# Two masked graph-attention layers with layer norms and seven-product block matmuls

A Trainium2 kernel in Tile, and a series of changes to it. Each change is traced through the code, then its result is given.

The kernel handles 128 graphs as 64 groups of two, and each step(s) advances several groups by one pipeline stage: layer 0 projections for group s, layer 0 scores for s - 1, and layer 1 work for older groups. TensorE multiplies into eight PSUM banks, four in the rotating pool ps_mm and four under the ps_st tags a, f, a0 and f0. ScalarE does the exponentials and many copies, VectorE the masks, reductions and PSUM adds, GpSimd the block sums and the softmax scaling. The weight products use a seven-product block scheme, so weight_sums, weight_sums_0 and weight_sums_out each overwrite one quarter of a weight and fill side buffers such as wsqk, for w1 and wo1 after the transposing parts in setup have written that weight. The framework derives all semaphores from the accesses in code order, and a tag's slot passes on when every accessor of its old tile is done.

## The inputs

The reference program's inputs, by name, type and shape:

~~~text
x: float32 [128, 128, 512]
adj: bool [128, 128, 128]
L0_gnn_Wq: float32 [512, 256]
L0_gnn_Wk: float32 [512, 256]
L0_gnn_Wv: float32 [512, 256]
L0_gnn_Wo: float32 [256, 512]
L0_gnn_bo: float32 [512]
L1_gnn_gamma: float32 [512]
L1_gnn_beta: float32 [512]
L1_gnn_w_qkv: float32 [1536, 512]
L1_gnn_w_out: float32 [512, 512]
L1_gnn_b_out: float32 [512]
~~~

## The kernel

This version passes the check below.

~~~python
from contextlib import ExitStack
import numpy as np
import concourse.bass as bass
import concourse.tile as tile
from concourse import mybir
from concourse._compat import with_exitstack
from concourse.masks import make_identity
F32 = mybir.dt.float32
U8 = mybir.dt.uint8
AF = mybir.ActivationFunctionType
ALU = mybir.AluOpType
AX = mybir.AxisListType
PSUM = bass.MemoryType.PSUM
P = 128
D = 64
G = 2
EPS = 1e-5
NEG0 = -float(np.finfo(np.float32).max)
NEG1 = -1e9
SCALE = D ** -0.5
@with_exitstack
def kernel_body(ctx: ExitStack, tc: tile.TileContext, x, adj, wq, wk, wv, wo, bo,
                            gamma, beta, w_qkv, w_out, b_out, out):
    nc = tc.nc
    B, N, E = x.shape
    KC = E // P
    NG = B // G
    T = G * N
    INNER = (wq.shape[1], w_out.shape[1])
    HEADS = (INNER[0] // D, INNER[1] // D)
    const = ctx.enter_context(tc.tile_pool(name="const", bufs=1))
    one = ctx.enter_context(tc.tile_pool(name="one", bufs=1))
    two = ctx.enter_context(tc.tile_pool(name="two", bufs=2))
    three = ctx.enter_context(tc.tile_pool(name="three", bufs=3))
    six = ctx.enter_context(tc.tile_pool(name="six", bufs=6))
    dram = ctx.enter_context(tc.tile_pool(name="dram", bufs=2, space=bass.MemoryType.DRAM))
    ps_mm = ctx.enter_context(tc.tile_pool(name="ps_mm", bufs=4, space=PSUM))
    ps_st = ctx.enter_context(tc.tile_pool(name="ps_st", bufs=1, space=PSUM))
    ctx.enter_context(tc.manual_schedule())
    def mm_tile(name):
        return ps_mm.tile([P, 512], F32, tag="mm", name=name)
    later, latest = [], []
    def flush(what=later):
        while what:
            what.pop(0)()
    R, M = {}, {}
    spare = []
    def spare_rows(pool, tag, n):
        rows_n = pool.tile([P, n, E], F32, tag=tag, name=f"raw_{tag}_{len(spare)}")
        spare.extend(rows_n[:, i] for i in range(n))
    for i in range(4):
        spare_rows(six, "r", 2)
    for tag, n in (("qk1", 4), ("v1", 2), ("xT1", 2)):
        spare_rows(one, tag, n)
    def load(g):
        if g >= NG:
            return
        R[g] = six.tile([P, G, E], F32, tag="r", name=f"r_{g}")
        M[g] = six.tile([P, G, N], U8, tag="m", name=f"m_{g}")
        nc.sync.dma_start(R[g], x[g * G:(g + 1) * G].rearrange("b n e -> n b e"))
        nc.sync.dma_start(M[g], adj[g * G:(g + 1) * G].rearrange("b i j -> i b j"))
    R[0] = six.tile([P, G, E], F32, tag="r", name="r_0")
    M[0] = six.tile([P, G, N], U8, tag="m", name="m_0")
    for b in range(G):
        nc.sync.dma_start(R[0][:, b], x[b])
    ident = const.tile([P, P], F32, name="ident")
    make_identity(nc, ident)
    eye = const.tile([P, P], U8, name="eye")
    nc.vector.tensor_copy(eye, ident)
    mhalf = const.tile([P, 4], F32, name="mhalf")
    nc.gpsimd.memset(mhalf, -0.5)
    HF = INNER[0] // 2
    w0 = const.tile([P, KC, 2, 3, HF], F32, name="w0")
    ws0 = const.tile([P, 3, KC // 2, 3, HF], F32, name="ws0")
    for h in range(2):
        for i, w in enumerate((wq, wk, wv)):
            nc.sync.dma_start(w0[:, :, h, i, :], w[:, h * HF:(h + 1) * HF].rearrange("(c p) f -> p c f", p=P))
    nc.sync.dma_start(M[0], adj[:G].rearrange("b i j -> i b j"))
    load(1)
    wo0 = const.tile([P, INNER[0] // P, E], F32, name="wo0")
    nc.sync.dma_start(wo0, wo.rearrange("(c p) f -> p c f", p=P))
    bias0 = const.tile([P, E], F32, name="bias0")
    nc.sync.dma_start(bias0, bo[None, :].to_broadcast([P, E]))
    bias1 = const.tile([P, E], F32, name="bias1")
    w1 = const.tile([P, KC, 3 * INNER[1]], F32, name="w1")
    wo1 = const.tile([P, INNER[1] // P, E], F32, name="wo1")
    gb_raw = const.tile([2 * KC, P], F32, name="gb_raw")
    gb = const.tile([P, 2 * KC], F32, name="gb")
    setup = []
    def load_transposed(dst, src, name, scaled=0):
        rows, cols = src.shape
        raws = []
        for r in range(rows // P):
            raw = spare.pop(0)
            nc.sync.dma_start(raw, src[r * P:(r + 1) * P, :])
            raws.append(raw)
        def part(r):
            raw = raws[r]
            pt = mm_tile(f"{name}t_{r}")
            for c in range(cols // P):
                nc.tensor.transpose(pt[:, c * P:(c + 1) * P], raw[:, c * P:(c + 1) * P], ident)
            to = dst[:, :, r * P:(r + 1) * P]
            pt = pt.rearrange("p (c f) -> p c f", f=P)
            if r * P < scaled:
                nc.scalar.activation(to, pt, AF.Copy, scale=SCALE)
            elif r % 2:
                nc.scalar.copy(to, pt)
            else:
                nc.vector.tensor_copy(to, pt)
        setup.extend(lambda r=r: part(r) for r in range(rows // P))
    nc.sync.dma_start(gb_raw[:KC], gamma.rearrange("(c p) -> c p", p=P))
    nc.sync.dma_start(gb_raw[KC:], beta.rearrange("(c p) -> c p", p=P))
    def turn_gamma_beta():
        pt = mm_tile("gb_t")
        nc.tensor.transpose(pt[:, :2 * KC], gb_raw, ident[:2 * KC, :2 * KC])
        nc.vector.tensor_copy(gb, pt[:, :2 * KC])
    I1 = INNER[1]
    KH = KC // 2
    w1qk = w1[:, :, :2 * I1].rearrange("p c (t h f) -> p c t h f", t=2, h=2)
    w1v = w1[:, :, 2 * I1:].rearrange("p c (h f) -> p c h f", h=2)
    wsqk = const.tile([P, 3, KH, 2, I1 // 2], F32, name="wsqk")
    wsv = const.tile([P, 3, KH, I1 // 2], F32, name="wsv")
    def combine(eng, *sets):
        for n in range(4):
            for b11, b12, b21, b22, t2, t3, t4 in sets:
                o, a, b = ((b12, b12, b11), (t2, b22, b12), (t3, t2, b11), (t4, b21, t2))[n]
                eng.tensor_tensor(o, a, b, op=ALU.subtract)
    def weight_sums(w, ws):
        sets = []
        for c in range(KH):
            if w is w1qk:
                quarters = [w[:, d, :, h] for d in (c, KH + c) for h in range(2)]
            else:
                quarters = [w[:, d, h] for d in (c, KH + c) for h in range(2)]
            sets.append((*quarters, *(ws[:, i, c] for i in range(3))))
        combine(nc.vector, *sets)
    def weight_sums_0(eng, lo, hi):
        combine(eng, tuple(t.rearrange("p c t f -> p c (t f)") for t in (
            *(w0[:, c:c + KH, h, lo:hi] for c in (0, KH) for h in range(2)),
            *(ws0[:, i, :, lo:hi] for i in range(3)))))
    WSO = tuple(const.tile([P, 3, i // P // 2, E // 2], F32, name=f"wso{l}") for l, i in enumerate(INNER))
    def weight_sums_out(l):
        hk = INNER[l] // P // 2
        w = (wo0, wo1)[l]
        combine(nc.vector, (*(w[:, c:c + hk, h * E // 2:(h + 1) * E // 2] for c in (0, hk) for h in range(2)),
                            *(WSO[l][:, i] for i in range(3))))
    load_transposed(w1, w_qkv, "w_qkv", scaled=INNER[1])
    setup.append(turn_gamma_beta)
    load_transposed(wo1, w_out, "w_out")
    setup.append(setup.pop(-3))
    nc.sync.dma_start(bias1, b_out[None, :].to_broadcast([P, E]))
    WO = (wo0, wo1)
    RATIO, XT, QK, V, QKV = {}, {}, {}, {}, {}
    def put(t, name):
        scr = dram.tile(list(t.shape), F32, tag=name.split("_")[0], name=name)
        nc.sync.dma_start(scr, t)
        return scr
    def fetch(dst, scr):
        src = scr.rearrange("(a r) q x -> r q a x", r=32)
        for q in range(4):
            nc.sync.dma_start(dst[32 * q:32 * q + 32], src[:, q])
    SCR, RAW = {}, {}
    def turn(l, g):
        if not 0 <= g < NG:
            return
        t = one.tile([P, 4, G * KC * 32], F32, tag="turned", bufs=2, name=f"turned{l}_{g}")
        for b in range(G):
            nc.vector.transpose(t.rearrange("p a (b c i) -> p a b c i", b=G, c=KC)[:, :, b],
                                R[g][:, b].rearrange("p (c a i) -> p a c i", a=4, i=32))
        SCR[l] = put(t, f"scr{l}_{g}")
    def arrive(l, g):
        if not 0 <= g < NG:
            return
        RAW[l] = one.tile([P, 4, G, KC, 32], F32, tag="raw", name=f"raw{l}_{g}")
        fetch(RAW[l].rearrange("p a b c i -> p a (b c i)"), SCR[l])
    def transposed(g):
        xT = XT[0, g] = one.tile([P, KC, T], F32, tag="xT0", name=f"xT0_{g}")
        for b in range(G):
            pt = mm_tile(f"xt{g}_{b}")
            for c in range(KC):
                nc.tensor.transpose(pt[:, c * N:(c + 1) * N], R[g][:, b, c * P:(c + 1) * P], ident)
            (nc.scalar.copy, nc.vector.tensor_copy)[b](xT[:, :, b * N:(b + 1) * N],
                                                       pt.rearrange("p (c n) -> p c n", c=KC))
        if g > 0:
            sums(0, g)
    def in_order(g):
        if not 0 <= g < NG:
            return
        xT = XT[0, g] = one.tile([P, KC, T], F32, tag="xT0", name=f"xT0_{g}")
        for b in range(G):
            nc.scalar.copy(xT[:, :, b * N:(b + 1) * N].rearrange("p c (a j) -> p a c j", a=4),
                           RAW[0][:, :, b])
    def finish(g, half):
        if not 0 <= g < NG:
            return
        raw = RAW[1]
        if half == 0:
            XT[1, g] = one.tile([P, KC, T], F32, tag="xT1", name=f"xT1_{g}")
        xT = XT[1, g]
        for c in range(half * KH, (half + 1) * KH):
            nc.scalar.activation(xT[:, c, :].rearrange("p (b a j) -> p b a j", b=G, a=4),
                                 raw[:, :, :, c, :].rearrange("p a b j -> p b a j"),
                                 AF.Identity, bias=gb[:, KC + c:KC + c + 1], scale=gb[:, c:c + 1])
        if half == 1:
            sums(1, g)
    def finish_direct(g):
        xT = XT[1, g] = one.tile([P, KC, T], F32, tag="xT1", name=f"xT1_{g}")
        for b in range(G):
            pt = mm_tile(f"ht{g}_{b}")
            for c in range(KC):
                nc.tensor.transpose(pt[:, c * N:(c + 1) * N], R[g][:, b, c * P:(c + 1) * P], ident)
            for c in range(KC):
                o, i = xT[:, c, b * N:(b + 1) * N], pt[:, c * N:(c + 1) * N]
                scale, bias = gb[:, c:c + 1], gb[:, KC + c:KC + c + 1]
                if b == 0:
                    nc.scalar.activation(o, i, AF.Identity, bias=bias, scale=scale)
                else:
                    nc.vector.tensor_scalar(o, i, scale, bias, op0=ALU.mult, op1=ALU.add)
        sums(1, g)
    def sums(l, g):
        if not 0 <= g < NG:
            return
        xs = XS[l, g] = one.tile([P, 4, KH, N], F32, tag=f"xs{l}", name=f"xs{l}_{g}")
        halves_sums(xs, XT[l, g].rearrange("p (h c) (b n) -> p b h c n", h=2, b=2))
    def halves_sums(xs, a):
        s1, s2, s3, s4 = (xs[:, i] for i in range(4))
        for o, a0, a1, op in ((s1, a[:, 1, 0], a[:, 1, 1], ALU.add),
                              (s2, s1, a[:, 0, 0], ALU.subtract),
                              (s4, a[:, 0, 1], s2, ALU.subtract),
                              (s3, a[:, 0, 0], a[:, 1, 0], ALU.subtract)):
            nc.gpsimd.tensor_tensor(o, a0, a1, op=op)
    XS, ACC, EV = {}, {}, {}
    INTO = {1: ("a", True), 2: ("c", True), 6: ("a", False), 5: ("f", True), 7: ("a", False),
            4: ("a", False), 3: ("f", False)}
    def product(kind, g, i):
        if not 0 <= g < NG:
            return
        xT = XT[1, g].rearrange("p (h c) (b n) -> p b h c n", h=2, b=2)
        xs = XS[1, g]
        left = {1: xT[:, 0, 0], 2: xT[:, 0, 1], 3: xs[:, 3], 4: xT[:, 1, 1], 5: xs[:, 0],
                6: xs[:, 1], 7: xs[:, 2]}[i]
        w, ws = (w1qk, wsqk) if kind == "qk" else (w1v, wsv)
        def right(c):
            return {1: lambda: w[:, c, :, 0] if kind == "qk" else w[:, c, 0],
                    2: lambda: w[:, KH + c, :, 0] if kind == "qk" else w[:, KH + c, 0],
                    3: lambda: w[:, KH + c, :, 1] if kind == "qk" else w[:, KH + c, 1],
                    4: lambda: ws[:, 2, c], 5: lambda: w[:, c, :, 1] if kind == "qk" else w[:, c, 1],
                    6: lambda: ws[:, 0, c], 7: lambda: ws[:, 1, c]}[i]()
        which, first = INTO[i]
        if first and which == "c":
            ACC[kind, which] = mm_tile(f"{kind}{which}_{g}")
        elif first:
            ACC[kind, which] = ps_st.tile([P, 512], F32, tag=which, name=f"{kind}{which}_{g}")
        acc = ACC[kind, which]
        if kind == "qk":
            todo = [(acc[:, (t * 2 + j) * P:(t * 2 + j + 1) * P], right(c)[:, t, j * P:(j + 1) * P],
                     left[:, c], c) for t in range(2) for j in range(2) for c in range(KH)]
        else:
            todo = [(acc[:, :I1 // 2], left[:, c], right(c), c) for c in range(KH)]
        for n, (o, lhsT, rhs, c) in enumerate(todo):
            nc.tensor.matmul(o, lhsT, rhs, start=first and n == 0, stop=n == len(todo) - 1,
                             skip_group_check=True)
        taken(kind, g, i, acc)
    def taken(kind, g, i, acc):
        if i == 1:
            if kind == "qk":
                QK[1, g] = one.tile([P, 2 * I1 // P, T], F32, tag="qk1", name=f"qk1_{g}")
            else:
                V[1, g] = one.tile([P, G, I1], F32, tag="v1", name=f"v1_{g}")
        n = 512 if kind == "qk" else I1 // 2
        src = acc[:, :n]
        def whole(b, h):
            if kind == "qk":
                return QK[1, g].rearrange("p (t h j) n -> p t h j n", t=2, h=2)[:, :, h, :, b * N:(b + 1) * N]
            return V[1, g][:, b, h * n:(h + 1) * n]
        def like(ap, b, h):
            return ap.rearrange("p (t j n) -> p t j n", t=2, j=2) if kind == "qk" else ap
        if i in (1, 5, 6):
            e = one.tile([P, 512], F32, tag=f"e{i}", name=f"e{kind}{i}_{g}")[:, :n]
            EV[kind, i] = e
            nc.scalar.copy(e, src)
        elif i == 4:
            nc.scalar.copy(whole(1, 0), like(src, 1, 0))
        elif i in (2, 3, 7):
            b, h, e = {2: (0, 0, 1), 3: (0, 1, 6), 7: (1, 1, 5)}[i]
            nc.vector.tensor_add(whole(b, h), like(src, b, h), like(EV[kind, e], b, h))
    def product_0(g, *which):
        if not 0 <= g < NG:
            return
        xT = XT[0, g].rearrange("p (h c) (b n) -> p b h c n", h=2, b=2)
        xs = XS[0, g]
        for i in which:
            left = {1: xT[:, 0, 0], 2: xT[:, 0, 1], 3: xs[:, 3], 4: xT[:, 1, 1], 5: xs[:, 0],
                    6: xs[:, 1], 7: xs[:, 2]}[i]
            right = {1: w0[:, :KH, 0], 2: w0[:, KH:, 0], 3: w0[:, KH:, 1], 4: ws0[:, 2],
                     5: w0[:, :KH, 1], 6: ws0[:, 0], 7: ws0[:, 1]}[i]
            bank, first = INTO[i]
            if i == 1:
                QKV[g] = two.tile([P, G, 2, 3, P], F32, tag="qkv0", name=f"qkv0_{g}")
            if first and bank == "c":
                ACC[0, bank] = mm_tile(f"c0_{g}")
            elif first:
                ACC[0, bank] = ps_st.tile([P, 512], F32, tag=f"{bank}0", name=f"{bank}0_{g}")
            acc = ACC[0, bank]
            todo = [(t, c) for t in range(3) for c in range(KH)]
            for n, (t, c) in enumerate(todo):
                lhsT, rhs = (right[:, c, t], left[:, c]) if t < 2 else (left[:, c], right[:, c, t])
                nc.tensor.matmul(acc[:, t * P:(t + 1) * P], lhsT, rhs, start=first and n == 0,
                                 stop=n == len(todo) - 1, skip_group_check=True)
            src = acc[:, :3 * P]
            def whole(b, h):
                return QKV[g][:, b, h].rearrange("p t n -> p (t n)")
            if i in (1, 5, 6):
                EV[0, i] = one.tile([P, 512], F32, tag=f"e{i}", name=f"e0_{i}_{g}")[:, :3 * P]
                nc.scalar.copy(EV[0, i], src)
            elif i == 4:
                nc.scalar.copy(whole(1, 0), src)
            else:
                b, h, e = {2: (0, 0, 1), 3: (0, 1, 6), 7: (1, 1, 5)}[i]
                nc.vector.tensor_add(whole(b, h), src, EV[0, e])
    def plain_0(*what):
        xT = XT[0, 0]
        for kind, i in what:
            acc = mm_tile(f"plain_{kind}{i}")[:, :2 * P]
            for c in range(KC):
                lhsT, rhs = ((xT[:, c, i * N:(i + 1) * N], w0[:, c, :, 2]) if kind == 2 else
                             (w0[:, c, i, kind], xT[:, c]))
                nc.tensor.matmul(acc, lhsT, rhs, start=c == 0, stop=c == KC - 1)
            acc = acc.rearrange("p (x n) -> p x n", x=2)
            if kind == 0:
                nc.scalar.activation(QKV[0][:, :, i, 0], acc, AF.Copy, scale=SCALE)
            elif kind == 1:
                nc.vector.tensor_copy(QKV[0][:, :, i, 1], acc)
            else:
                nc.scalar.copy(QKV[0][:, i, :, 2], acc)
    def out_product(l, g, *which):
        if not 0 <= g < NG:
            return
        aT = AT[l, g]
        hk = INNER[l] // P // 2
        w, ws = WO[l], WSO[l]
        EH = E // 2
        for i in which:
            sums_at = {3: 3, 5: 0, 6: 1, 7: 2}
            left = (SO[l, g][:, sums_at[i]] if i in sums_at else
                    {1: aT[:, 0, :hk], 2: aT[:, 0, hk:], 4: aT[:, 1, hk:]}[i])
            right = {1: w[:, :hk, :EH], 2: w[:, hk:, :EH], 3: w[:, hk:, EH:], 4: ws[:, 2],
                     5: w[:, :hk, EH:], 6: ws[:, 0], 7: ws[:, 1]}[i]
            bank, first = INTO[i]
            if first and bank == "c":
                ACC["o", bank] = mm_tile(f"oc{l}_{g}")
            elif first:
                ACC["o", bank] = ps_st.tile([P, 512], F32, tag=(bank, f"{bank}0")[l == 1 or g >= NG - 2],
                                          name=f"o{bank}{l}_{g}")
            acc = ACC["o", bank][:, :EH]
            for c in range(hk):
                nc.tensor.matmul(acc, left[:, c], right[:, c], start=first and c == 0, stop=c == hk - 1,
                                 skip_group_check=True)
            b, h = {1: (0, 0), 2: (0, 0), 6: (0, 1), 3: (0, 1), 5: (1, 1), 7: (1, 1), 4: (1, 0)}[i]
            part = R[g][:, b, h * EH:(h + 1) * EH]
            nc.vector.tensor_add(part, acc, part)
    SM, TOTAL, NMAX, PT, AT, SO = {}, {}, {}, {}, {}, {}
    K0, K1 = HEADS[0] // 2, HEADS[1] // 2
    PARTS = (0, 1, 2)
    def group_of(s, part):
        g = s - (3 if part else 1)
        return g if 0 <= g < NG else None
    def scores(s):
        made = {}
        for part in PARTS:
            g = group_of(s, part)
            if g is None:
                continue
            if part == 1:
                ps = [ps_st.tile([P, 512], F32, tag=t, name=f"sc{part}_{g}_{t}") for t in ("a0", "f0")]
            else:
                ps = [mm_tile(f"sc{part}_{g}_{i}") for i in range(2)]
            ps = [x.rearrange("p (k n) -> p k n", n=N) for x in ps]
            if part == 0:
                for b in range(G):
                    for h in range(HEADS[0]):
                        r = slice((h % 2) * D, (h % 2 + 1) * D)
                        q_, k_ = (QKV[g][r, b, h // 2, i, :] for i in range(2))
                        nc.tensor.matmul(ps[h % 2][:, b * K0 + h // 2, :], q_, k_, start=True, stop=True)
            else:
                t = slice((part - 1) * N, part * N)
                for h in range(HEADS[1]):
                    r = slice((h % 2) * D, (h % 2 + 1) * D)
                    q_, k_ = (QK[1, g][r, i * K1 + h // 2, t] for i in range(2))
                    nc.tensor.matmul(ps[h % 2][:, h // 2, :], q_, k_, start=True, stop=True)
            made[part] = ps
        return made
    def with_self(g):
        if 0 <= g < NG:
            nc.vector.tensor_tensor(M[g], M[g], eye[:, None, :].to_broadcast([P, G, N]), op=ALU.max)
    def cleared(s, *parts):
        for part in parts:
            if group_of(s, part) is not None:
                sm = SM[part] = one.tile([P, 2, K1, N], F32, tag=f"sm{part}", name=f"sm{part}_{s}")
                nc.gpsimd.memset(sm, NEG1 if part else NEG0)
    def masked(made, s, *parts):
        for part in parts:
            g = group_of(s, part)
            if g is None:
                continue
            for i in range(2):
                if part == 0:
                    mask = M[g][:, :, None, :].to_broadcast([P, G, K0, N])
                    o, sc = (x.rearrange("p (b k) n -> p b k n", b=G) for x in (SM[0][:, i], made[0][i]))
                else:
                    mask = M[g][:, part - 1, None, :].to_broadcast([P, K1, N])
                    o, sc = SM[part][:, i], made[part][i]
                nc.vector.copy_predicated(o, mask, sc)
    def maxima(s, *parts):
        for part in parts:
            if group_of(s, part) is not None:
                NMAX[part] = one.tile([P, 2, K1], F32, tag=f"nmax{part}", name=f"nmax{part}_{s}")
                nc.vector.tensor_reduce(NMAX[part], SM[part], AX.X, ALU.max, negate=True)
                TOTAL[part] = one.tile([P, 2, K1], F32, tag=f"total{part}", name=f"total{part}_{s}")
    def exps(s, part, *halves):
        if group_of(s, part) is None:
            return
        sm, nmax, total = SM[part], NMAX[part], TOTAL[part]
        for i in halves:
            for k in range(K1):
                nc.scalar.activation(sm[:, i, k, :], sm[:, i, k, :], AF.Exp, bias=nmax[:, i, k:k + 1],
                                     accum_out=total[:, i, k:k + 1])
    def normalised(s, *parts):
        for part in parts:
            if group_of(s, part) is None:
                continue
            rec = one.tile([P, 2, K1], F32, tag=f"rec{part}", name=f"rec{part}_{s}")
            nc.vector.reciprocal(rec, TOTAL[part])
            nc.gpsimd.tensor_tensor(SM[part], SM[part], rec[:, :, :, None].to_broadcast([P, 2, K1, N]),
                                    op=ALU.mult)
    def turned_tile(s, part):
        pT = PT[group_of(s, part), part] = one.tile([P, 4, 2 * K1, 32], F32, tag=f"pT{part}",
                                                    name=f"pT{part}_{s}")
        return pT
    def blocks(s, *parts):
        for part in parts:
            if group_of(s, part) is not None:
                t = one.tile([P, 4, 2 * K1 * 32], F32, tag="turned", bufs=2, name=f"turnedp{part}_{s}")
                nc.vector.transpose(t.rearrange("p q (h r) -> p q h r", r=32),
                                    SM.pop(part).rearrange("p i k (q r) -> p q (i k) r", r=32))
                SCR["p", part] = put(t, f"scrp{part}_{s}")
    def probs_arrive(s, *parts):
        for part in parts:
            if group_of(s, part) is not None:
                fetch(turned_tile(s, part).rearrange("p a h i -> p a (h i)"), SCR.pop(("p", part)))
    def blocks_direct(s, *parts):
        for part in parts:
            if group_of(s, part) is None:
                continue
            sm, pT = SM.pop(part), turned_tile(s, part)
            for i in range(2):
                pt = mm_tile(f"pt{part}_{s}_{i}")
                for k in range(K1):
                    nc.tensor.transpose(pt[:, k * N:(k + 1) * N], sm[:, i, k, :], ident)
                (nc.scalar.copy, nc.vector.tensor_copy)[i](
                    pT[:, :, i * K1:(i + 1) * K1, :].rearrange("p a h r -> p h a r"),
                    pt.rearrange("p (h a r) -> p h a r", h=K1, a=4))
    def attend(s, *parts):
        for part in parts or PARTS:
            l = min(part, 1)
            g = s - (2, 4)[l]
            if not 0 <= g < NG:
                continue
            K = (K0, K1)[l]
            if part != 2:
                AT[l, g] = one.tile([P, G, K, N], F32, tag=f"aT{l}", name=f"aT{l}_{g}")
            pT = PT.pop((g, part))
            if part == 2:
                pm = mm_tile(f"av{part}_{g}")
            else:
                pm = ps_st.tile([P, 512], F32, tag="af"[part], name=f"av{part}_{g}")
            pm = pm.rearrange("p (k n) -> p k n", n=N)
            for b in range(G) if l == 0 else (part - 1,):
                for h in range(HEADS[l]):
                    i, kk = h % 2, h // 2
                    at = b * K0 + kk if l == 0 else kk
                    v = (QKV[g][:, b, kk, 2, i * D:(i + 1) * D] if l == 0
                         else V[1, g][:, b, h * D:(h + 1) * D])
                    nc.tensor.matmul(pm[i * D:(i + 1) * D, at, :].rearrange("p (a r) -> p a r", r=32), v,
                                     pT[:, :, i * K1 + at, :], start=True, stop=True)
            if l == 0:
                nc.scalar.copy(AT[l, g].rearrange("p b k n -> p (b k) n"), pm)
            else:
                nc.scalar.copy(AT[l, g][:, part - 1], pm)
    def out_sums(l, g):
        if not 0 <= g < NG:
            return
        K = HEADS[l] // 2
        so = SO[l, g] = one.tile([P, 4, K // 2, N], F32, tag=("so", "xs0")[l], name=f"so{l}_{g}")
        halves_sums(so, AT[l, g].rearrange("p b (h c) n -> p b h c n", h=2))
    def addend(l, g):
        if not 0 <= g < NG:
            return
        if l == 1:
            for b in range(G):
                nc.scalar.activation(R[g][:, b], R[g][:, b], AF.Copy, scale=RATIO[g][:, b:b + 1])
        nc.gpsimd.tensor_tensor(R[g], R[g], (bias0, bias1)[l][:, None, :].to_broadcast([P, G, E]),
                                op=ALU.add)
    MV = {}
    def stats(l, g, b):
        if not 0 <= g < NG:
            return
        if b == 0:
            MV[l, g] = two.tile([P, G, nc.vector.BN_AGGR_DIM], F32, tag="mv", name=f"mv{l}_{g}")
        st = three.tile([P, nc.vector.BN_STATS_DIM], F32, tag="st", name="st")
        nc.vector.bn_stats(st, R[g][:, b])
        nc.vector.bn_aggr(MV[l, g][:, b], st)
        if b == G - 1:
            roots(l, g)
    def power(l, g, var, n, plus, times=1.0):
        ve = two.tile([P, G], F32, tag=f"ve{n}", name=f"ve{l}{n}_{g}")
        nc.gpsimd.tensor_scalar(ve, var, times, plus, op0=ALU.mult, op1=ALU.add)
        root = two.tile([P, G], F32, tag=f"root{n}", name=f"root{l}{n}_{g}")
        nc.gpsimd.tensor_tensor(root, ve, mhalf[:, :G], op=ALU.pow)
        return ve, root
    def roots(l, g):
        mv = MV[l, g]
        if l == 0:
            ve1, root = power(l, g, mv[:, :, 1], 1, EPS * EPS, 1.0 + EPS)
        else:
            ve1, root = power(l, g, mv[:, :, 1], 1, EPS)
        shift = two.tile([P, G], F32, tag="shift", name=f"shift{l}_{g}")
        nc.gpsimd.tensor_tensor(shift, mv[:, :, 0], root, op=ALU.mult)
        nc.gpsimd.tensor_scalar_mul(shift, shift, -1.0)
        def ratios():
            ratio = RATIO[g] = three.tile([P, G], F32, tag="ratio", bufs=5, name=f"ratio_{g}")
            _, root0 = power(l, g, mv[:, :, 1], 0, EPS)
            nc.gpsimd.tensor_tensor(ratio, ve1, root, op=ALU.mult)
            nc.gpsimd.tensor_tensor(ratio, ratio, root0, op=ALU.mult)
        def norms():
            for b in range(G):
                nc.scalar.activation(R[g][:, b], R[g][:, b], AF.Identity, bias=shift[:, b:b + 1],
                                     scale=root[:, b:b + 1])
            if l == 1:
                nc.sync.dma_start(out[g * G:(g + 1) * G].rearrange("b n e -> n b e"), R[g])
        later.append(norms)
        if l == 0:
            latest.append(ratios)
    def whole_again():
        part = wo1[:, :K1 // 2, E // 2:]
        nc.vector.tensor_add(part, part, wo1[:, :K1 // 2, :E // 2])
    def out_plain(g, b, *steps):
        n = E // 2
        if 0 in steps:
            ACC["op", b] = ps_st.tile([P, 512], F32, tag=("a0", "f0")[b], name=f"op_{b}")
        acc = ACC["op", b]
        for i in steps:
            h = slice(i * n, (i + 1) * n)
            for c in range(K1):
                nc.tensor.matmul(acc[:, h], AT[1, g][:, b, c], wo1[:, c, h], start=i == 0 and c == 0,
                                 stop=c == K1 - 1, skip_group_check=True)
    def norm_plain(g, b):
        row = R[g][:, b]
        n = E // 2
        acc = ACC["op", b]
        st = two.tile([P, 2, nc.vector.BN_STATS_DIM], F32, tag="st_last", name=f"st_last{b}")
        for i in range(2):
            h = slice(i * n, (i + 1) * n)
            nc.vector.tensor_add(row[:, h], acc[:, h], row[:, h])
            nc.vector.bn_stats(st[:, i], row[:, h])
        mv = two.tile([P, nc.vector.BN_AGGR_DIM], F32, tag="mv", name=f"mv_last{b}")
        nc.vector.bn_aggr(mv, st)
        ve, root = (two.tile([P, 1], F32, tag=t, name=f"{t}_last{b}") for t in ("ve1", "root1"))
        nc.gpsimd.tensor_scalar(ve, mv[:, 1:2], 1.0, EPS, op0=ALU.mult, op1=ALU.add)
        nc.gpsimd.tensor_tensor(root, ve, mhalf[:, :1], op=ALU.pow)
        nc.vector.tensor_scalar(row, row, mv[:, 0:1], root, op0=ALU.subtract, op1=ALU.mult)
        nc.sync.dma_start(out[g * G + b], row)
    def v(g, *which):
        for i in which:
            product("v", g, i)
    def qk(g, *which):
        for i in which:
            product("qk", g, i)
    def prepare(n):
        for _ in range(min(n, len(setup))):
            setup.pop(0)()
    def opening():
        QKV[0] = two.tile([P, G, 2, 3, P], F32, tag="qkv0", name="qkv0_0")
        cleared(1, 0)
        transposed(0)
        plain_0((0, 0), (1, 0), (0, 1), (1, 1), (2, 0))
        for h in range(2):
            nc.scalar.activation(w0[:, :, h, 0, :], w0[:, :, h, 0, :], AF.Copy, scale=SCALE)
        weight_sums_0(nc.gpsimd, 0, 2)
        made = scores(1)
        plain_0((2, 1))
        masked(made, 1, 0)
        maxima(1, 0)
        transposed(1)
        weight_sums_0(nc.vector, 2, 3)
        exps(1, 0, 0)
        product_0(1, 1, 2)
        exps(1, 0, 1)
        prepare(2)
        load(2)
        normalised(1, 0)
        product_0(1, 6, 5)
        prepare(2)
        weight_sums_out(0)
        addend(0, 0)
        product_0(1, 7)
        blocks_direct(1, 0)
        cleared(2, 0)
        prepare(2)
        product_0(1, 3)
        prepare(4)
        product_0(1, 4)
        transposed(2)
    def step(s):
        direct = s in (2, 3)
        made = scores(s)
        load(s + 1)
        if s > 2:
            in_order(s)
            sums(0, s)
        masked(made, s, 0, 1, 2)
        attend(s)
        maxima(s, 0)
        if s > 3:
            maxima(s, 1)
        out_sums(0, s - 2)
        exps(s, 0, 0)
        product_0(s, 1)
        exps(s, 0, 1)
        out_product(0, s - 2, 1, 2, 5)
        if s == 3:
            maxima(s, 1)
        maxima(s, 2)
        product_0(s, 2)
        normalised(s, 0)
        out_product(0, s - 2, 6, 3)
        exps(s, 1, 0)
        stats(0, s - 2, 0)
        product_0(s, 6)
        exps(s, 1, 1)
        out_product(0, s - 2, 7)
        product_0(s, 5)
        out_product(0, s - 2, 4)
        stats(0, s - 2, 1)
        exps(s, 2, 0)
        product_0(s, 7)
        exps(s, 2, 1)
        normalised(s, 1)
        product_0(s, 3)
        blocks(s, 0)
        flush()
        product_0(s, 4)
        if direct:
            prepare(len(setup) - (s == 2))
        else:
            turn(1, s - 2)
        out_sums(1, s - 4)
        v(s - 3, 1, 2)
        out_product(1, s - 4, 1)
        if not direct:
            arrive(1, s - 2)
        blocks(s, 1)
        probs_arrive(s, 0)
        v(s - 3, 6, 5)
        out_product(1, s - 4, 2)
        normalised(s, 2)
        v(s - 3, 7, 3)
        turn(0, s + 1)
        v(s - 3, 4)
        flush(latest)
        cleared(s + 1, 0, 1)
        if direct:
            finish_direct(s - 2)
        else:
            finish(s - 2, 0)
        if s == 2:
            weight_sums(w1qk, wsqk)
            prepare(1)
        out_product(1, s - 4, 6, 5)
        if not direct:
            finish(s - 2, 1)
        out_product(1, s - 4, 7, 3, 4)
        blocks(s, 2)
        probs_arrive(s, 1)
        stats(1, s - 4, 0)
        stats(1, s - 4, 1)
        arrive(0, s + 1)
        probs_arrive(s, 2)
        cleared(s + 1, 2)
        addend(0, s - 1)
        with_self(s - 2)
        qk(s - 2, 1, 2, 6)
        flush()
        qk(s - 2, 5)
        addend(1, s - 3)
        qk(s - 2, 7, 3, 4)
        if s == 2:
            weight_sums(w1v, wsv)
        if s == 3:
            weight_sums_out(1)
    def closing(s):
        made = scores(s)
        masked(made, s, 0, 1, 2)
        attend(s)
        out_sums(0, s - 2)
        out_sums(1, s - 4)
        maxima(s, 0, 1)
        v(s - 3, 1, 2)
        exps(s, 0, 0)
        out_product(0, s - 2, 1)
        v(s - 3, 6)
        exps(s, 0, 1)
        out_product(0, s - 2, 2, 5)
        maxima(s, 2)
        v(s - 3, 5)
        exps(s, 1, 0)
        out_product(0, s - 2, 6, 3)
        normalised(s, 0)
        v(s - 3, 7)
        exps(s, 1, 1)
        out_product(0, s - 2, 7)
        stats(0, s - 2, 0)
        v(s - 3, 3)
        out_product(0, s - 2, 4)
        stats(0, s - 2, 1)
        v(s - 3, 4)
        out_product(1, s - 4, 1, 2)
        flush()
        exps(s, 2, 0)
        normalised(s, 1)
        blocks(s, 0)
        out_product(1, s - 4, 6, 5)
        finish_direct(s - 2)
        exps(s, 2, 1)
        flush(latest)
        out_product(1, s - 4, 7, 3, 4)
        blocks(s, 1)
        normalised(s, 2)
        probs_arrive(s, 0, 1)
        stats(1, s - 4, 0)
        stats(1, s - 4, 1)
        qk(s - 2, 1)
        cleared(s + 1, 0, 1)
        blocks(s, 2)
        probs_arrive(s, 2)
        cleared(s + 1, 2)
        addend(0, s - 1)
        addend(1, s - 3)
        with_self(s - 2)
        qk(s - 2, 2, 6)
        flush()
        qk(s - 2, 5, 7, 3, 4)
    def last():
        s = NG + 2
        made = scores(s)
        masked(made, s, 1)
        maxima(s, 1)
        attend(s)
        exps(s, 1, 0)
        masked(made, s, 2)
        maxima(s, 2)
        v(s - 3, 1)
        exps(s, 1, 1)
        out_product(1, s - 4, 1, 2)
        exps(s, 2, 0, 1)
        out_sums(1, s - 4)
        normalised(s, 1)
        v(s - 3, 2, 6)
        addend(1, s - 3)
        v(s - 3, 5)
        out_product(1, s - 4, 6, 5)
        whole_again()
        normalised(s, 2)
        v(s - 3, 7)
        blocks_direct(s, 1)
        v(s - 3, 3)
        out_product(1, s - 4, 7, 3)
        stats(1, s - 4, 0)
        out_product(1, s - 4, 4)
        v(s - 3, 4)
        attend(s + 1, 1)
        stats(1, s - 4, 1)
        blocks_direct(s, 2)
        flush()
        out_plain(NG - 1, 0, 0)
        attend(s + 1, 2)
        out_plain(NG - 1, 0, 1)
        norm_plain(NG - 1, 0)
        out_plain(NG - 1, 1, 0, 1)
        norm_plain(NG - 1, 1)
    opening()
    for s in range(2, NG):
        step(s)
    closing(NG)
    closing(NG + 1)
    last()
_INS = ['x', 'adj', 'L0_gnn_Wq', 'L0_gnn_Wk', 'L0_gnn_Wv', 'L0_gnn_Wo', 'L0_gnn_bo', 'L1_gnn_gamma',
        'L1_gnn_beta', 'L1_gnn_w_qkv', 'L1_gnn_w_out', 'L1_gnn_b_out']
_OUTS = [((128, 128, 512), 'float32')]
def kernel(**inputs):
    import numpy as _np
    import concourse.bacc as _bacc
    import concourse.tile as _tile
    from concourse import mybir as _mybir
    from concourse.bass_utils import run_bass_kernel_spmd as _run
    nc = _bacc.Bacc("TRN2", target_bir_lowering=False, num_devices=1)
    arrays, args = {}, []
    for name in _INS:
        a = _np.ascontiguousarray(inputs[name])
        arrays[f"in_{name}_dram"] = a
        args.append(nc.dram_tensor(f"in_{name}_dram", a.shape, _mybir.dt.from_np(a.dtype), kind="ExternalInput").ap())
    for i, (shape, dtype) in enumerate(_OUTS):
        dt = _mybir.dt.from_np(_np.dtype(dtype))
        args.append(nc.dram_tensor(f"out_{i}_dram", shape, dt, kind="ExternalOutput").ap())
    with _tile.TileContext(nc) as tc:
        kernel_body(tc, *args)
    r = _run(nc, [arrays], core_ids=[0])
    got = tuple(r.results[0][f"out_{i}_dram"] for i in range(len(_OUTS)))
    return got[0]
~~~

## The check

Each version is built for the chip and then run in the instruction-level simulator with its race detector on. The run must end, and the outputs must be finite and agree with the reference within bounds. A version can fail by a data race (a PSUM bank conflict among them), a semaphore race, a deadlock, NaN or inf, wrong values, a read of memory that it has not written, or a refusal by the build. The simulator fills memory that was never written with NaN and refuses most reads of bytes that still belong to an earlier tile. Tile gives a tile its slot at its first write; tiles of one tag take their slots in the order in which the code first writes them, while other ready work may be reordered; a deadlock over slots is found when the kernel is built.

## Change 1, to the kernel above

~~~diff
--- before.py
+++ after.py
@@ -125,15 +125,15 @@
             for b11, b12, b21, b22, t2, t3, t4 in sets:
                 o, a, b = ((b12, b12, b11), (t2, b22, b12), (t3, t2, b11), (t4, b21, t2))[n]
                 eng.tensor_tensor(o, a, b, op=ALU.subtract)
-    def weight_sums(w, ws):
+    def weight_sums(eng, w, ws, *cs):
         sets = []
-        for c in range(KH):
+        for c in cs:
             if w is w1qk:
                 quarters = [w[:, d, :, h] for d in (c, KH + c) for h in range(2)]
             else:
                 quarters = [w[:, d, h] for d in (c, KH + c) for h in range(2)]
             sets.append((*quarters, *(ws[:, i, c] for i in range(3))))
-        combine(nc.vector, *sets)
+        combine(eng, *sets)
     def weight_sums_0(eng, lo, hi):
         combine(eng, tuple(t.rearrange("p c t f -> p c (t f)") for t in (
             *(w0[:, c:c + KH, h, lo:hi] for c in (0, KH) for h in range(2)),
@@ -203,7 +203,7 @@
                                  AF.Identity, bias=gb[:, KC + c:KC + c + 1], scale=gb[:, c:c + 1])
         if half == 1:
             sums(1, g)
-    def finish_direct(g):
+    def finish_direct(g, summed=True):
         xT = XT[1, g] = one.tile([P, KC, T], F32, tag="xT1", name=f"xT1_{g}")
         for b in range(G):
             pt = mm_tile(f"ht{g}_{b}")
@@ -216,7 +216,8 @@
                     nc.scalar.activation(o, i, AF.Identity, bias=bias, scale=scale)
                 else:
                     nc.vector.tensor_scalar(o, i, scale, bias, op0=ALU.mult, op1=ALU.add)
-        sums(1, g)
+        if summed:
+            sums(1, g)
     def sums(l, g):
         if not 0 <= g < NG:
             return
@@ -554,21 +555,28 @@
             for c in range(K1):
                 nc.tensor.matmul(acc[:, h], AT[1, g][:, b, c], wo1[:, c, h], start=i == 0 and c == 0,
                                  stop=c == K1 - 1, skip_group_check=True)
+    LAST = {}
+    def stats_plain(g, b, i):
+        row = R[g][:, b]
+        n = E // 2
+        h = slice(i * n, (i + 1) * n)
+        if i == 0:
+            LAST["st", b] = two.tile([P, 2, nc.vector.BN_STATS_DIM], F32, tag="st_last", name=f"st_last{b}")
+        st = LAST["st", b]
+        nc.vector.tensor_add(row[:, h], ACC["op", b][:, h], row[:, h])
+        nc.vector.bn_stats(st[:, i], row[:, h])
+        if i == 0:
+            return
+        mv = LAST["mv", b] = two.tile([P, nc.vector.BN_AGGR_DIM], F32, tag="mv", name=f"mv_last{b}")
+        nc.vector.bn_aggr(mv, st)
+        ve, root = (two.tile([P, 1], F32, tag=t, name=f"{t}_last{b}") for t in ("ve1", "root1"))
+        LAST["root", b] = root
+        nc.gpsimd.tensor_scalar(ve, mv[:, 1:2], 1.0, EPS, op0=ALU.mult, op1=ALU.add)
+        nc.gpsimd.tensor_tensor(root, ve, mhalf[:, :1], op=ALU.pow)
     def norm_plain(g, b):
         row = R[g][:, b]
-        n = E // 2
-        acc = ACC["op", b]
-        st = two.tile([P, 2, nc.vector.BN_STATS_DIM], F32, tag="st_last", name=f"st_last{b}")
-        for i in range(2):
-            h = slice(i * n, (i + 1) * n)
-            nc.vector.tensor_add(row[:, h], acc[:, h], row[:, h])
-            nc.vector.bn_stats(st[:, i], row[:, h])
-        mv = two.tile([P, nc.vector.BN_AGGR_DIM], F32, tag="mv", name=f"mv_last{b}")
-        nc.vector.bn_aggr(mv, st)
-        ve, root = (two.tile([P, 1], F32, tag=t, name=f"{t}_last{b}") for t in ("ve1", "root1"))
-        nc.gpsimd.tensor_scalar(ve, mv[:, 1:2], 1.0, EPS, op0=ALU.mult, op1=ALU.add)
-        nc.gpsimd.tensor_tensor(root, ve, mhalf[:, :1], op=ALU.pow)
-        nc.vector.tensor_scalar(row, row, mv[:, 0:1], root, op0=ALU.subtract, op1=ALU.mult)
+        nc.vector.tensor_scalar(row, row, LAST["mv", b][:, 0:1], LAST["root", b], op0=ALU.subtract,
+                                op1=ALU.mult)
         nc.sync.dma_start(out[g * G + b], row)
     def v(g, *which):
         for i in which:
@@ -608,7 +616,9 @@
         cleared(2, 0)
         prepare(2)
         product_0(1, 3)
-        prepare(4)
+        prepare(2)
+        weight_sums(nc.gpsimd, w1qk, wsqk, 0)
+        prepare(2)
         product_0(1, 4)
         transposed(2)
     def step(s):
@@ -627,11 +637,14 @@
         exps(s, 0, 0)
         product_0(s, 1)
         exps(s, 0, 1)
+        if s == 3:
+            product_0(s, 2)
         out_product(0, s - 2, 1, 2, 5)
         if s == 3:
             maxima(s, 1)
         maxima(s, 2)
-        product_0(s, 2)
+        if s != 3:
+            product_0(s, 2)
         normalised(s, 0)
         out_product(0, s - 2, 6, 3)
         exps(s, 1, 0)
@@ -674,7 +687,7 @@
         else:
             finish(s - 2, 0)
         if s == 2:
-            weight_sums(w1qk, wsqk)
+            weight_sums(nc.vector, w1qk, wsqk, 1)
             prepare(1)
         out_product(1, s - 4, 6, 5)
         if not direct:
@@ -695,7 +708,7 @@
         addend(1, s - 3)
         qk(s - 2, 7, 3, 4)
         if s == 2:
-            weight_sums(w1v, wsv)
+            weight_sums(nc.vector, w1v, wsv, 0, 1)
         if s == 3:
             weight_sums_out(1)
     def closing(s):
@@ -720,22 +733,23 @@
         exps(s, 1, 1)
         out_product(0, s - 2, 7)
         stats(0, s - 2, 0)
+        exps(s, 2, 0)
         v(s - 3, 3)
         out_product(0, s - 2, 4)
         stats(0, s - 2, 1)
         v(s - 3, 4)
         out_product(1, s - 4, 1, 2)
         flush()
-        exps(s, 2, 0)
+        exps(s, 2, 1)
         normalised(s, 1)
         blocks(s, 0)
         out_product(1, s - 4, 6, 5)
-        finish_direct(s - 2)
-        exps(s, 2, 1)
+        finish_direct(s - 2, False)
+        normalised(s, 2)
+        sums(1, s - 2)
         flush(latest)
         out_product(1, s - 4, 7, 3, 4)
         blocks(s, 1)
-        normalised(s, 2)
         probs_arrive(s, 0, 1)
         stats(1, s - 4, 0)
         stats(1, s - 4, 1)
@@ -762,10 +776,11 @@
         v(s - 3, 1)
         exps(s, 1, 1)
         out_product(1, s - 4, 1, 2)
-        exps(s, 2, 0, 1)
+        exps(s, 2, 0)
         out_sums(1, s - 4)
         normalised(s, 1)
         v(s - 3, 2, 6)
+        exps(s, 2, 1)
         addend(1, s - 3)
         v(s - 3, 5)
         out_product(1, s - 4, 6, 5)
@@ -785,8 +800,12 @@
         out_plain(NG - 1, 0, 0)
         attend(s + 1, 2)
         out_plain(NG - 1, 0, 1)
+        stats_plain(NG - 1, 0, 0)
+        stats_plain(NG - 1, 0, 1)
+        out_plain(NG - 1, 1, 0, 1)
+        stats_plain(NG - 1, 1, 0)
         norm_plain(NG - 1, 0)
-        out_plain(NG - 1, 1, 0, 1)
+        stats_plain(NG - 1, 1, 1)
         norm_plain(NG - 1, 1)
     opening()
     for s in range(2, NG):
~~~

The change moves chunk 0 of the w1qk sums to GpSimd in opening(), calls product_0(3, 2) earlier, reorders exps, normalised and sums in closing() and last(), and splits norm_plain in two. Two things are to be checked: whether every w_qkv part that fills w1qk has run before weight_sums reads it, and whether both halves of exps(s, 2) precede each normalised(s, 2).

load_transposed cuts w_qkv into twelve parts, and part r writes `dst[:, :, r * P:(r + 1) * P]`, 128 columns of all four chunks. w1qk is columns 0 to 1023, which parts 0 to 7 fill. In opening() three `prepare(2)` calls run parts 0 to 5, and a fourth after `product_0(1, 3)` runs 6 and 7, ahead of `weight_sums(nc.gpsimd, w1qk, wsqk, 0)`. Parts 8 and 9 write from column 1024 on, so the updated quarters stay. Chunk 1 follows in step(2), before `qk(s - 2, 1, 2, 6)`.

In closing() `exps(s, 2, 0)` and `exps(s, 2, 1)` both follow `maxima(s, 2)` and precede the single `normalised(s, 2)`, which precedes `blocks(s, 2)`. In last() the two halves also stand before its one `normalised(s, 2)`.

`sums(1, s - 2)` still precedes `qk(s - 2, 1)`. product_0(3, 2) comes after attend(3), the last reader of the slot QKV[3] takes, and before the next e1 tile in v(0, 1). The tags st_last, mv, ve1 and root1 have two buffers for the two final rows.

Verdict: it passes the check.

Result: the version passed the check.

## Change 2, to the kernel above

~~~diff
--- before.py
+++ after.py
@@ -125,15 +125,15 @@
             for b11, b12, b21, b22, t2, t3, t4 in sets:
                 o, a, b = ((b12, b12, b11), (t2, b22, b12), (t3, t2, b11), (t4, b21, t2))[n]
                 eng.tensor_tensor(o, a, b, op=ALU.subtract)
-    def weight_sums(w, ws):
+    def weight_sums(eng, w, ws, *cs):
         sets = []
-        for c in range(KH):
+        for c in cs:
             if w is w1qk:
                 quarters = [w[:, d, :, h] for d in (c, KH + c) for h in range(2)]
             else:
                 quarters = [w[:, d, h] for d in (c, KH + c) for h in range(2)]
             sets.append((*quarters, *(ws[:, i, c] for i in range(3))))
-        combine(nc.vector, *sets)
+        combine(eng, *sets)
     def weight_sums_0(eng, lo, hi):
         combine(eng, tuple(t.rearrange("p c t f -> p c (t f)") for t in (
             *(w0[:, c:c + KH, h, lo:hi] for c in (0, KH) for h in range(2)),
@@ -608,7 +608,9 @@
         cleared(2, 0)
         prepare(2)
         product_0(1, 3)
-        prepare(4)
+        prepare(2)
+        weight_sums(nc.gpsimd, w1qk, wsqk, 0)
+        prepare(2)
         product_0(1, 4)
         transposed(2)
     def step(s):
@@ -627,11 +629,14 @@
         exps(s, 0, 0)
         product_0(s, 1)
         exps(s, 0, 1)
+        if s == 3:
+            product_0(s, 2)
         out_product(0, s - 2, 1, 2, 5)
         if s == 3:
             maxima(s, 1)
         maxima(s, 2)
-        product_0(s, 2)
+        if s != 3:
+            product_0(s, 2)
         normalised(s, 0)
         out_product(0, s - 2, 6, 3)
         exps(s, 1, 0)
@@ -674,7 +679,7 @@
         else:
             finish(s - 2, 0)
         if s == 2:
-            weight_sums(w1qk, wsqk)
+            weight_sums(nc.vector, w1qk, wsqk, 1)
             prepare(1)
         out_product(1, s - 4, 6, 5)
         if not direct:
@@ -695,7 +700,7 @@
         addend(1, s - 3)
         qk(s - 2, 7, 3, 4)
         if s == 2:
-            weight_sums(w1v, wsv)
+            weight_sums(nc.vector, w1v, wsv, 0, 1)
         if s == 3:
             weight_sums_out(1)
     def closing(s):
~~~

The change gives weight_sums an engine and a chunk list, runs chunk 0 of w1qk on GpSimd inside opening(), and calls product_0(3, 2) ahead of out_product. Two things are to be checked: whether all columns of w1qk that chunk 0 reads are written before the GpSimd combine, and whether EV[0, 1] and a ps_mm slot are available to product_0(3, 2) at its new place.

For c = 0 the quarters are `w[:, d, :, h]` with d = 0 and 2, both t and both h: columns 0 to 1023 of two chunks. Each w_qkv part writes 128 columns of every chunk, so parts 0 to 7 are needed. Three `prepare(2)` calls run parts 0 to 5, the one after `product_0(1, 3)` runs 6 and 7, and then the GpSimd combine is issued. All its operands are SBUF tiles. Parts 8 and 9 write the v columns only, and chunk 1 is combined in step(2) before the first qk call.

At step 3 product_0(3, 1) stores EV[0, 1] with `nc.scalar.copy`; the next tile of tag e1 is written in v(0, 1), further down. scores(3) takes four ps_mm slots, two for part 0 and two for part 2, and masked reads all four before product_0(3, 2). attend(3) skips part 2 because g = -1. c0_3 and the later oc0_1 therefore need two of four free slots. QKV[3] is now first written after attend(3), the last reader of QKV[1], whose slot it takes.

Verdict: it passes the check.

Result: the version passed the check.

## Change 3, on top of change 1

~~~diff
--- before.py
+++ after.py
@@ -750,6 +750,7 @@
         flush(latest)
         out_product(1, s - 4, 7, 3, 4)
         blocks(s, 1)
+        normalised(s, 2)
         probs_arrive(s, 0, 1)
         stats(1, s - 4, 0)
         stats(1, s - 4, 1)
@@ -776,7 +777,7 @@
         v(s - 3, 1)
         exps(s, 1, 1)
         out_product(1, s - 4, 1, 2)
-        exps(s, 2, 0)
+        exps(s, 2, 0, 1)
         out_sums(1, s - 4)
         normalised(s, 1)
         v(s - 3, 2, 6)
~~~

The change adds a normalised(s, 2) call after blocks(s, 1) in closing() and makes the first exps call for part 2 in last() cover both halves. Two things are to be checked: whether SM[2] is multiplied by the reciprocal of TOTAL[2] exactly once before blocks(s, 2), and whether each half of SM[2] in last() passes through AF.Exp exactly once.

In the version it starts from, closing() already calls `normalised(s, 2)` between `finish_direct(s - 2, False)` and `sums(1, s - 2)`. Each call computes `nc.vector.reciprocal(rec, TOTAL[part])` and multiplies SM[part] in place. The added call comes after `blocks(s, 1)` and before `blocks(s, 2)`, which pops SM[2], and TOTAL[2] is unchanged between the two. The rows thus become p / total² instead of p / total. With s = 64 and 65, part 2 belongs to groups 61 and 62, so graphs 123 and 125 get shrunken attention.

In last() `exps(s, 2, 0, 1)` covers halves 0 and 1, while `exps(s, 2, 1)` still stands after `v(s - 3, 2, 6)`. Half 1 is written in place, so the second Exp takes p = exp(x - max) as its input and rewrites `total[:, i, k:k + 1]`. After `normalised(s, 2)` the weights are exp(p) over their sum, as the bias nmax cancels. Masked entries with p = 0 now count as exp(0), at worst a factor e below the largest. Half 1 holds the four odd heads of group 63's second graph, so graph 127 comes out wrong; every value stays finite.

Verdict: it gives wrong values.

Result: the version gave wrong values.

~~~text
output 0 (128, 128, 512): relative error 3.702e-02 (under 2e-2 is asked for); farthest at (127, 94, 202): -0.8989273309707642 for -2.080678939819336
~~~

## Change 4, to the kernel above

~~~diff
--- before.py
+++ after.py
@@ -631,7 +631,8 @@
         if s == 3:
             maxima(s, 1)
         maxima(s, 2)
-        product_0(s, 2)
+        if s != 3:
+            product_0(s, 2)
         normalised(s, 0)
         out_product(0, s - 2, 6, 3)
         exps(s, 1, 0)
~~~

The change puts the call product_0(s, 2) in step() under the condition s != 3. Two things are to be checked: whether QKV[3][:, 0, 0] is written before scores(4) and attend(5) read it, and whether the e1 tile held in EV[0, 1] at step 3 can pass its slot to the next e1 tile.

QKV[g] has four blocks (b, h). In product_0 products 1, 5 and 6 only fill EV, product 4 writes whole(1, 0), and the table `{2: (0, 0, 1), 3: (0, 1, 6), 7: (1, 1, 5)}` gives products 2, 3 and 7 the blocks (0, 0), (0, 1) and (1, 1). Product 2 is the sole writer of block (0, 0). At s = 3 the only call with 2 is now skipped, so QKV[3] gets three blocks of four. The pool two has two slots for tag qkv0, and qkv0_3 takes the one qkv0_1 held.

scores(4) has group_of(4, 0) = 3, and its first matmul, b = 0 and h = 0, reads `QKV[g][r, b, h // 2, i, :]`: block (0, 0) of QKV[3]. Those bytes were last written as qkv0_1, so the read is refused. A chip would score the first two heads of group 3's first graph with group 1's queries and keys.

The e1 tile of step 3 has one accessor, the `nc.scalar.copy` in product_0(3, 1). It is released after that write and v(0, 1) can take the slot, so no wait closes there.

Verdict: it reads memory that it has not written, or goes out of bounds.

Result: the version read memory that it had not written, or went out of bounds.

~~~text
RuntimeError: Attempt to read data for sbuf tensor qkv0_3_798 (id: 92) accessed memory that's potentially conflicting with
  - qkv0_1_244 (line 299, id: 40)
~~~

## Change 5, on top of change 2

~~~diff
--- before.py
+++ after.py
@@ -635,8 +635,7 @@
         if s == 3:
             maxima(s, 1)
         maxima(s, 2)
-        if s != 3:
-            product_0(s, 2)
+        product_0(s, 2)
         normalised(s, 0)
         out_product(0, s - 2, 6, 3)
         exps(s, 1, 0)
~~~

The change removes the s != 3 condition from the later product_0(s, 2) in step(), while the earlier call for s == 3 stays. Two things are to be checked: whether EV[0, 1] still holds the tile of product_0(3, 1) at every call that reads it, and whether each c0_3 tile obtains a ps_mm slot without a circular wait.

EV[0, 1] is assigned only where product_0 runs i = 1, and its tile has tag e1 with one buffer. At s = 3, `product_0(s, 1)` fills it once. Between the two calls with 2 stand `out_product(0, s - 2, 1, 2, 5)` and the maxima, none of which makes an e1 tile; the next one is written in v(0, 1), after both calls. Each call computes `nc.vector.tensor_add(whole(b, h), src, EV[0, e])`, which replaces block (0, 0). The product's operands `xT[:, 0, 1]` and `w0[:, KH:, 0]` do not change in between, so the second write stores the same sum.

scores(3) occupies the four ps_mm slots, and masked has read all of them before the first call. Then c0_3, oc0_1 and the second c0_3 are first written in that order: three tiles for four slots. Each is drained by an add that needs only its own matmuls and operands written earlier, so no tile waits on a later one. Products 6, 7 and 4 accumulate in ACC[0, "a"] under tag a0, products 5 and 3 under f0, which are other banks.

Verdict: it passes the check.

Result: the version passed the check.

## Change 6, on top of change 2

~~~diff
--- before.py
+++ after.py
@@ -133,7 +133,7 @@
             else:
                 quarters = [w[:, d, h] for d in (c, KH + c) for h in range(2)]
             sets.append((*quarters, *(ws[:, i, c] for i in range(3))))
-        combine(eng, *sets)
+        combine(nc.vector, *sets)
     def weight_sums_0(eng, lo, hi):
         combine(eng, tuple(t.rearrange("p c t f -> p c (t f)") for t in (
             *(w0[:, c:c + KH, h, lo:hi] for c in (0, KH) for h in range(2)),
~~~

The change makes weight_sums pass nc.vector to combine whatever engine its caller names, so the chunk 0 sums in opening() run on VectorE. Two things are to be checked: whether the new place of these subtractions in VectorE's order leaves no circular wait with the prepare parts and product_0, and whether w1qk and wsqk are final before the qk products read them.

Before the combine, parts 0 to 7 have been issued. Parts 0 to 3, 5 and 7 are evacuated by ScalarE, parts 4 and 6 by `nc.vector.tensor_copy`. The subtractions in VectorE's queue thus wait for ScalarE's copy of part 7. That copy needs the transposes of part 7, which need a DMA issued in the setup code and a ps_mm slot whose former tile is read by an earlier instruction. `product_0(1, 3)` has its VectorE add ahead of the subtractions too. Behind them come the copy of part 8 and transposed(2), and nothing ahead of the subtractions waits for those. Every wait points backward in the code, so no circle forms.

For w1qk combine is called once with c = 0 in opening() and once with c = 1 in step(2), which is all of KH = 2. The in-place quarter `w[:, c, :, 1]` of each chunk is therefore subtracted once, after all 1024 columns exist, and parts 8 to 11 write other columns. `qk(s - 2, 1, 2, 6)` in step(2) is the first reader of w1qk and wsqk as products. weight_sums_0 passes its own engine to combine and is untouched.

Verdict: it passes the check.

Result: the version passed the check.

## Change 7, on top of change 1

~~~diff
--- before.py
+++ after.py
@@ -615,10 +615,9 @@
         blocks_direct(1, 0)
         cleared(2, 0)
         prepare(2)
+        weight_sums(nc.gpsimd, w1qk, wsqk, 0)
         product_0(1, 3)
-        prepare(2)
-        weight_sums(nc.gpsimd, w1qk, wsqk, 0)
-        prepare(2)
+        prepare(4)
         product_0(1, 4)
         transposed(2)
     def step(s):
~~~

The change moves the GpSimd weight_sums of w1qk chunk 0 ahead of product_0(1, 3) and merges the two following prepare(2) calls into prepare(4). Two things are to be checked: whether every column of w1qk that combine reads has been written by the prepare calls before it, and whether no later part of setup overwrites a quarter that combine has updated in place.

Part r of w_qkv writes columns r * 128 to r * 128 + 127 of w1. Before `weight_sums(nc.gpsimd, w1qk, wsqk, 0)` opening() now has three `prepare(2)` calls, which run parts 0 to 5 and fill columns 0 to 767. In w1qk, split as t = 2, h = 2 and 256 columns, the quarter h = 1 covers columns 256 to 511 for t = 0 and 768 to 1023 for t = 1. The first step of combine is b12 = b12 - b11, with b12 = `w[:, 0, :, 1]`. Its t = 1 half belongs to parts 6 and 7, which are issued only by the `prepare(4)` after `product_0(1, 3)`. The subtraction has no earlier writer of those columns to wait for, and it reads parts of w1 that nothing has filled.

The second place is broken as well: parts 6 and 7 then copy raw weights over columns 768 to 1023, wiping out the difference in the t = 1 half of b12. The unwritten read is met first, because it occurs in the very first subtraction. On a chip the t = 1 half of wsqk's chunk 0 would hold sums of leftover bytes.

Verdict: it reads memory that it has not written, or goes out of bounds.

Result: the version read memory that it had not written, or went out of bounds.

~~~text
RuntimeError: Attempt to read data for sbuf tensor w1_118 (id: 25) accessed memory that's partially uninitialized
~~~
